# GNN edge-convolution kernel: node-table projection in the prologue rebuilt on a block-diagonal first-layer weight

A Trainium2 kernel in raw Bass, reviewed for correctness before it was run.

## The reference

~~~python
import numpy as np
import jax
import jax.numpy as jnp
def _softmax(x, axis=-1):
    return jax.nn.softmax(x, axis=axis)
def _gelu(x):
    return jax.nn.gelu(x, approximate=True)
def _silu(x):
    return jax.nn.silu(x)
def _sigmoid(x):
    return jax.nn.sigmoid(x)
def _layernorm(x, axis=-1, eps=1e-05):
    m = jnp.mean(x, axis=axis, keepdims=True)
    v = jnp.var(x, axis=axis, keepdims=True)
    return (x - m) / jnp.sqrt(v + eps)
def _scatter_add(tgt, idx, src, axis=0):
    return tgt.at[idx].add(src)
def _segment_sum(src, seg, n):
    return jax.ops.segment_sum(src, seg, n)
kernel_name = 'mk_gnn_preln_d1_gnn_r8_2806d4'
def setup_inputs(seed: int=0):
    np.random.seed(seed)
    _w = jnp.asarray
    def _rec_inputs():
        import jax
        import jax.numpy as jnp
        _gk = jax.random.key(seed)
        x = -0.000202 + 1 * jax.random.normal(jax.random.fold_in(_gk, 1), (12500, 64), jnp.float32)
        src = jax.random.randint(jax.random.fold_in(_gk, 2), (400000,), 0, 12500, jnp.int32)
        dst = jax.random.randint(jax.random.fold_in(_gk, 3), (400000,), 0, 12500, jnp.int32)
        _o = jnp.argsort(dst, stable=True)
        src = src[_o]
        dst = dst[_o]
        return (x, src, dst)
    x, src, dst = _rec_inputs()
    def _L0_gnn_setup():
        import jax, jax.numpy as jnp
        import numpy as np
        N_NODES = 12500
        N_EDGES = 200000
        IN_CH = 64
        OUT_CH = 64
        key = jax.random.key(seed)
        k1, k2, k3, k4 = jax.random.split(key, 4)
        x = jax.random.normal(k1, (N_NODES, IN_CH), dtype=jnp.float32)
        edge_index = jax.random.randint(k2, (2, N_EDGES), 0, N_NODES, dtype=jnp.int64)
        W1 = jax.random.normal(k3, (2 * IN_CH, OUT_CH), dtype=jnp.float32) * (1.0 / np.sqrt(2 * IN_CH))
        b1 = jnp.zeros((OUT_CH,), dtype=jnp.float32)
        W2 = jax.random.normal(k4, (OUT_CH, OUT_CH), dtype=jnp.float32) * (1.0 / np.sqrt(OUT_CH))
        b2 = jnp.zeros((OUT_CH,), dtype=jnp.float32)
        return {'x': x, 'edge_index': edge_index, 'W1': W1, 'b1': b1, 'W2': W2, 'b2': b2}
    _L0_gnn_all = _L0_gnn_setup()
    _L0_gnn_in = {k: v for k, v in _L0_gnn_all.items() if k in ('W1', 'b1', 'W2', 'b2')}
    del _L0_gnn_all
    return {'x': x, 'src': src, 'dst': dst, 'L0_gnn_W1': _L0_gnn_in['W1'], 'L0_gnn_b1': _L0_gnn_in['b1'], 'L0_gnn_W2': _L0_gnn_in['W2'], 'L0_gnn_b2': _L0_gnn_in['b2']}
def reference(x, src, dst, L0_gnn_W1, L0_gnn_b1, L0_gnn_W2, L0_gnn_b2):
    import jax
    import jax.numpy as jnp
    def _L0_gnn_ref(x, edge_index, W1, b1, W2, b2):
        import jax, jax.numpy as jnp
        import numpy as np
        N_NODES = 12500
        N_EDGES = 200000
        IN_CH = 64
        OUT_CH = 64
        src = edge_index[0]
        dst = edge_index[1]
        x_i = x[dst]
        x_j = x[src]
        feat = jnp.concatenate([x_i, x_j - x_i], axis=-1)
        h = jnp.maximum(feat @ W1 + b1, 0.0) @ W2 + b2
        out = jax.ops.segment_max(h, dst, num_segments=x.shape[0])
        return jnp.where(jnp.isneginf(out), 0.0, out)
    edge_index = jnp.stack([src, dst])
    h = jnp.maximum(_layernorm(x, axis=-1), 0.0)
    x = x + _L0_gnn_ref(h, edge_index, L0_gnn_W1, L0_gnn_b1, L0_gnn_W2, L0_gnn_b2)
    return x
_drawn_inputs = setup_inputs
def setup_inputs(seed=0):
    import zlib
    import numpy as np
    out = dict(_drawn_inputs(seed))
    spreads = {'L0_gnn_b1': (0.0, 0.1), 'L0_gnn_b2': (0.0, 0.1)}
    factors = {}
    for name, (base, spread) in spreads.items():
        noise = np.random.default_rng([zlib.crc32(name.encode()), seed]).standard_normal(out[name].shape)
        drawn = base * np.exp(spread * noise) if base else spread * noise
        out[name] = jnp.asarray(drawn.astype(out[name].dtype))
    for name, factor in factors.items():
        out[name] = (out[name] * factor).astype(out[name].dtype)
    return out
~~~

## The kernel before

This version failed with a data race:

~~~text
PsumBankConflict: PSUM bank conflict (core 0): PE WRITE(ps_m) and the earlier PE WRITE(ps_m) both use PSUM bank 3, partitions 0-31, and nothing orders them: the earlier instruction is PE instruction #7 and engine PE is only synchronized with PE instructions through #4. PSUM collision: two Tensor Engine matmuls from different row tiles (stationary operands at SBUF partitions 0 and 64, tiling mode 64x128) write the same PSUM bank quadrant (partitions 0-124 and 0-124) without ordering. The PE array runs different row tiles of one tiling mode concurrently; on trn2 this is NRT error 1004 (PSUM_COLLISION) at 4 or more fp32 columns per matmul and silently wrong sums at 1-2 columns. Order the two with a semaphore wait, or put them on different banks. (neuron-cc's scheduler fences such pairs, in a pass concourse does not run; Tile serializes the accesses to each PSUM bank.)
Prior Instruction I-3576 :  PE Matmult wait:S[ht_ready]>=1 out=[dt.float32@ps_m_set:[[1536, 125], [1, 128]]] in=[dt.float32@w1_cat_set:[[128, 64], [1, 128]], dt.float32@ht_set:[[512, 64], [1, 125]]] start_tensor_calc=True stop_tensor_calc=True tile_size=(64, 128) tile_position=(0, 0) 
Current Instruction I-3577 :  PE Matmult out=[dt.float32@ps_m_set+128:[[1536, 125], [1, 128]]] in=[dt.float32@w1_cat_set+8192:[[128, 64], [1, 128]], dt.float32@ht_set+32768:[[512, 64], [1, 125]]] start_tensor_calc=True stop_tensor_calc=True tile_size=(64, 128) tile_position=(64, 0) 
~~~

~~~python
from contextlib import ExitStack
import concourse.bass as bass
from concourse import mybir
F32 = mybir.dt.float32
BF16 = mybir.dt.bfloat16
I32 = mybir.dt.int32
U32 = mybir.dt.uint32
ALU = mybir.AluOpType
ACT = mybir.ActivationFunctionType
AX_X = mybir.AxisListType.X
FLT_MAX = 3.4028234663852886e38
EPS = 1e-5
P = 128
def edge_conv(nc, x, src, dst, W1, b1, W2, b2, out):
    N, C = x.shape
    E = src.shape[0]
    TILES = E // P
    CHUNK = 24
    RING = 10
    ITERS = TILES // (CHUNK * RING)
    CHUNKS = ITERS * RING
    TAIL = TILES - CHUNKS * CHUNK
    assert E == P * TILES and 0 < TAIL <= 8 and TAIL % 2 == 1
    W = CHUNK * C
    GROUP = 8
    GROUPS = CHUNK // GROUP
    NP = 125
    NJ = N // NP
    assert NP * NJ == N
    PIECES, PJ = 5, NJ // 5
    BLOCK = 640
    SAMPLES = E // BLOCK
    BLK_RING = 8
    BATCH = 10
    SEARCHES = NJ + 1
    BATCHES = [(a, min(a + BATCH, SEARCHES)) for a in range(0, SEARCHES, BATCH)]
    AE_RING = 5
    EARLY = 8
    ZW = 2500
    ZERO_DMAS = 8
    OUT_OF_RANGE = float(1 << 22)
    GATHER = 16 * CHUNK
    with ExitStack() as ctx:
        def sb(name, shape, dt=F32):
            return ctx.enter_context(nc.sbuf_tensor(name, shape, dt))
        def psum(name, shape, dt=F32):
            return ctx.enter_context(nc.psum_tensor(name, shape, dt))
        def sem(name):
            return ctx.enter_context(nc.semaphore(name))
        a_table = nc.dram_tensor("a_table", [N, C], F32).ap()
        b_table = nc.dram_tensor("b_table", [N, C], F32).ap()
        a_edges = nc.dram_tensor("a_edges", [E, C], F32).ap()
        states = nc.dram_tensor("states", [E, C], F32).ap()
        rows = sb("rows", [P, RING, W])
        a_fill = sb("a_fill", [P, AE_RING, W])
        state = sb("state", [P, 2, W])
        zt = sb("zt", [P, GROUPS, 512])
        src_idx = sb("src_idx", [P, RING, CHUNK], I32)
        same = sb("same", [P, TILES + CHUNK])
        keep = sb("keep", [P, 2, 2, CHUNK])
        dst_all = sb("dst_all", [P, TILES + 1], I32)
        xs = sb("xs", [P, NJ, C])
        a_rows = sb("a_rows", [P, NJ, C])
        squares = rows[:, RING - 2, 0:PJ * C]
        smp = rows[:, RING - 1, 0:SAMPLES]
        smp_f = rows[0:1, RING - 1, BLOCK:BLOCK + SAMPLES]
        ht = sb("ht", [P, 2, 256])
        blocks = a_fill[:, :, :].rearrange("p s w -> p (s w)").bitcast(I32)[:, 0:BLK_RING * BLOCK].rearrange(
            "p (s k) -> p s k", k=BLOCK)
        junk_act = zt[:, :, :].rearrange("p g w -> p (g w)").bitcast(mybir.dt.int8)
        junk_dve = sb("junk_dve", [P, 2, BLOCK], mybir.dt.int8)
        ones_row = sb("ones_row", [P, BLOCK], BF16)
        ident = sb("ident", [P, P])
        ones = sb("ones", [P, P])
        w1_raw = sb("w1_raw", [P, 2, C])
        w1_cat = sb("w1_cat", [P, 2, C])
        w2_diag = sb("w2_diag", [P, 2, C])
        b1_rows = sb("b1_rows", [P, C])
        b2_rows = sb("b2_rows", [P, C])
        smp_i = sb("smp_i", [1, SAMPLES], I32)
        nid_i = sb("nid_i", [P, SEARCHES], I32)
        nid = sb("nid", [P, SEARCHES])
        nid_half = sb("nid_half", [P, SEARCHES])
        sign1 = sb("sign1", [P, SEARCHES])
        blk2 = sb("blk2", [P, SEARCHES])
        blk_idx = sb("blk_idx", [P, SEARCHES], I32)
        below = sb("below", [P, SEARCHES])
        first = sb("first", [P, SEARCHES])
        empty = sb("empty", [P, NJ])
        first_idx = sb("first_idx", [P, NJ], I32)
        last_idx = sb("last_idx", [P, NJ], I32)
        tmp_n = sb("tmp_n", [P, NJ])
        stat = sb("stat", [P, PIECES, 5, PJ])
        eps = sb("eps", [P, 1])
        lane = sb("lane", [P, 12])
        lane_i = sb("lane_i", [P, 2], I32)
        diag = sb("diag", [P, 2, P])
        caps = sb("caps", [C, 2, P])
        carry = sb("carry", [C, P])
        carry_cap = sb("carry_cap", [C, P])
        head = sb("head", [P, C])
        head_new = sb("head_new", [P, C])
        ps_t = psum("ps_t", [P, GROUPS, 512])
        ps_m = psum("ps_m", [P, GROUPS, 512])
        ps_s = psum("ps_s", [P, 2, 512])
        x_loaded = [sem(f"x_loaded{q}") for q in range(PIECES)]
        weights_loaded = sem("weights_loaded")
        w2_loaded = sem("w2_loaded")
        samples_loaded = sem("samples_loaded")
        dst_loaded = sem("dst_loaded")
        zero_row_set = sem("zero_row_set")
        zeros_stored = sem("zeros_stored")
        w2_cleared = sem("w2_cleared")
        pool_const = sem("pool_const")
        pool_step = sem("pool_step")
        dve_step = sem("dve_step")
        fill_step = sem("fill_step")
        max_step = sem("max_step")
        samples_f = sem("samples_f")
        samples_bc = sem("samples_bc")
        samples_sb = sem("samples_sb")
        consts_set = sem("consts_set")
        level1_done = sem("level1_done")
        blk_ready = sem("blk_ready")
        blk_loaded = [sem(f"blk_loaded{s}") for s in range(BLK_RING)]
        blk_used = sem("blk_used")
        centred = sem("centred")
        squared = sem("squared")
        var_ready = sem("var_ready")
        sd_ready = sem("sd_ready")
        h_ready = sem("h_ready")
        ht_ps = sem("ht_ps")
        ht_ready = sem("ht_ready")
        ab_ps = sem("ab_ps")
        a_ready = sem("a_ready")
        b_ready = sem("b_ready")
        w1_ready = sem("w1_ready")
        b_stored = sem("b_stored")
        a_stored = sem("a_stored")
        scatter_ready = sem("scatter_ready")
        a_scattered = sem("a_scattered")
        lane_idx_ready = sem("lane_idx_ready")
        first_count = sem("first_count")
        fill_init = sem("fill_init")
        diag_ready = sem("diag_ready")
        caps_ps = sem("caps_ps")
        caps_ready = sem("caps_ready")
        same_ready = sem("same_ready")
        src_first = sem("src_first")
        chunk_open = sem("chunk_open")
        src_loaded = [sem(f"src_loaded{s}") for s in range(RING)]
        gathered = [sem(f"gathered{s}") for s in range(RING)]
        a_loaded = [sem(f"a_loaded{s}") for s in range(AE_RING)]
        a_free = sem("a_free")
        keep_ready = sem("keep_ready")
        z_ready = sem("z_ready")
        z_turned = sem("z_turned")
        relu_done = sem("relu_done")
        messages = sem("messages")
        state_ready = sem("state_ready")
        state_stored = [sem(f"state_stored{s}") for s in range(2)]
        last_turned = sem("last_turned")
        carry_ready = sem("carry_ready")
        carry_turned = sem("carry_turned")
        head_loaded = sem("head_loaded")
        head_ready = sem("head_ready")
        head_stored = sem("head_stored")
        maxima_preset = sem("maxima_preset")
        maxima = [sem(f"maxima{g}") for g in range(NJ // BATCH)]
        x_again = sem("x_again")
        out_ready = sem("out_ready")
        out_stored = sem("out_stored")
        x_nodes = x.rearrange("(p j) c -> p j c", p=NP)
        out_nodes = out.rearrange("(p j) c -> p j c", p=NP)
        a_nodes = a_table.rearrange("(p j) c -> p j c", p=NP)
        b_nodes = b_table.rearrange("(p j) c -> p j c", p=NP)
        src_lanes = src.rearrange("(p t) -> p t", p=P)
        dst_lanes = dst.rearrange("(p t) -> p t", p=P)
        dst_blocks = dst.rearrange("(b k) -> b k", k=BLOCK)
        a_lanes = a_edges.rearrange("(p t) c -> p (t c)", p=P)
        state_lanes = states.rearrange("(p t) c -> p (t c)", p=P)
        def at(index, column):
            return bass.IndirectOffsetOnAxis(ap=index[:, column:column + 1], axis=0)
        def pairs(tiles):
            return [(k, min(2, tiles - k)) for k in range(0, tiles, 2)]
        def groups(tiles):
            return [(g, min(GROUP, tiles - g * GROUP)) for g in range((tiles + GROUP - 1) // GROUP)]
        block = ctx.enter_context(nc.Block())
        @block.sync
        def _(sp):
            for q in range(PIECES):
                sp.dma_start(xs[0:NP, q * PJ:(q + 1) * PJ, :],
                             x_nodes[:, q * PJ:(q + 1) * PJ, :]).then_inc(x_loaded[q], 16)
            sp.dma_start(dst_all[:, 1:], dst_lanes).then_inc(dst_loaded, 16)
            sp.dma_start(src_idx[:, :, :].rearrange("p r k -> p (r k)"),
                         src_lanes[:, 0:RING * CHUNK]).then_inc(src_first, 16)
            sp.dma_start(b1_rows[0:NP, :], b1.rearrange("(o c) -> o c", o=1).to_broadcast((NP, C))
                         ).then_inc(weights_loaded, 16)
            sp.dma_start(b2_rows[0:NP, :], b2.rearrange("(o c) -> o c", o=1).to_broadcast((NP, C))
                         ).then_inc(weights_loaded, 16)
            sp.wait_ge(w2_cleared, 1)
            for h in range(2):
                sp.dma_start(w2_diag[h * C:(h + 1) * C, h, :], W2).then_inc(w2_loaded, 16)
            sp.wait_ge(zero_row_set, 1)
            reps = TILES * C // ZW
            for z in range(ZERO_DMAS):
                n = reps // ZERO_DMAS
                dst_ap = a_lanes[:, z * n * ZW:(z + 1) * n * ZW].rearrange("p (r w) -> p r w", w=ZW)
                zero = state[:, :, :].rearrange("p s w -> p (s w)")[:, 0:ZW].rearrange("p (o w) -> p o w", o=1)
                sp.dma_start(dst_ap, zero.to_broadcast((P, n, ZW))).then_inc(zeros_stored, 16)
                if z < PIECES:
                    sp.wait_ge(b_ready, (z + 1) * PJ // 4)
                    sp.dma_start(b_nodes[:, z * PJ:(z + 1) * PJ, :],
                                 xs[0:NP, z * PJ:(z + 1) * PJ, :]).then_inc(b_stored, 16)
                    sp.wait_ge(a_ready, (z + 1) * PJ // 4)
                    sp.dma_start(a_nodes[:, z * PJ:(z + 1) * PJ, :],
                                 a_rows[0:NP, z * PJ:(z + 1) * PJ, :]).then_inc(a_stored, 16)
            sp.wait_ge(b_stored, 16 * PIECES)
            sp.dma_start(xs[0:NP, :, :], x_nodes).then_inc(x_again, 16)
            sp.wait_ge(zeros_stored, 16 * ZERO_DMAS)
            sp.wait_ge(a_scattered, 16 * NJ)
            def load_a(c, k, tiles=CHUNK):
                sp.wait_ge(a_free, c + 1)
                sp.dma_start(a_fill[:, k % AE_RING, 0:tiles * C],
                             a_lanes[:, bass.ds(c * W, tiles * C)]).then_inc(a_loaded[k % AE_RING], 16)
            with sp.Fori(0, ITERS - 1) as i:
                for k in range(RING):
                    load_a(i * RING + k, k)
                    sp.wait_ge(gathered[k], (i + 1) * GATHER)
                    sp.dma_start(src_idx[:, k, :], src_lanes[:, bass.ds((i * RING + RING + k) * CHUNK, CHUNK)]
                                 ).then_inc(src_loaded[k], 16)
            for k in range(RING):
                load_a((ITERS - 1) * RING + k, k)
                if k == 0:
                    sp.wait_ge(gathered[0], ITERS * GATHER)
                    sp.dma_start(src_idx[:, 0, 0:TAIL], src_lanes[:, CHUNKS * CHUNK:TILES]
                                 ).then_inc(src_loaded[0], 16)
            load_a(CHUNKS, RING, TAIL)
            for g in range(NJ // BATCH):
                sp.wait_ge(out_ready, g + 1)
                sp.dma_start(out_nodes[:, g * BATCH:(g + 1) * BATCH, :],
                             a_rows[0:NP, g * BATCH:(g + 1) * BATCH, :]).then_inc(out_stored, 16)
            sp.wait_ge(out_stored, 16 * (NJ // BATCH))
        @block.gpsimd
        def _(pool):
            nc.gpsimd.iota(nid_i[0:NP, :], pattern=[[1, SEARCHES]], base=0, channel_multiplier=NJ).then_inc(pool_const, 1)
            nc.gpsimd.memset(ones[:, :], 1.0).then_inc(pool_step, 1)
            nc.gpsimd.memset(ident[:, :], 0.0).then_inc(pool_step, 1)
            nc.gpsimd.iota(lane_i[:, 0:1], pattern=[[0, 1]], base=-1, channel_multiplier=TILES).then_inc(pool_const, 1)
            pool.wait_ge(pool_step, 2)
            nc.gpsimd.affine_select(out=ident[:, :], in_=ident[:, :], compare_op=ALU.not_equal, fill=1.0, base=0,
                                    pattern=[[-1, P]], channel_multiplier=1).then_inc(pool_const, 1)
            def gather_chunk(slot, tiles=CHUNK):
                for t in range(tiles):
                    nc.gpsimd.indirect_dma_start(
                        out=rows[:, slot, t * C:(t + 1) * C], out_offset=None,
                        in_=b_table, in_offset=at(src_idx[:, slot, :], t)).then_inc(gathered[slot], 16)
            for j in range(SEARCHES):
                if j % BATCH == 0:
                    pool.wait_ge(blk_ready, j // BATCH + 1)
                if j >= BLK_RING:
                    pool.wait_ge(blk_used, j - BLK_RING + 1)
                nc.gpsimd.indirect_dma_start(
                    out=blocks[0:NP, j % BLK_RING, :], out_offset=None,
                    in_=dst_blocks, in_offset=at(blk_idx[0:NP, :], j)).then_inc(blk_loaded[j % BLK_RING], 16)
            pool.wait_ge(src_first, 16)
            pool.wait_ge(b_stored, 16 * PIECES)
            for c in range(EARLY):
                gather_chunk(c)
            pool.wait_ge(lane_idx_ready, 1)
            pool.wait_ge(a_stored, 16 * PIECES)
            pool.wait_ge(zeros_stored, 16 * ZERO_DMAS)
            nc.gpsimd.indirect_dma_start(
                out=a_fill[:, AE_RING - 1, W - C:W], out_offset=None,
                in_=a_table, in_offset=at(dst_all[:, :], 1)).then_inc(fill_init, 16)
            pool.wait_ge(scatter_ready, 1)
            for j in range(NJ):
                nc.gpsimd.indirect_dma_start(
                    out=a_edges, out_offset=at(first_idx[0:NP, :], j), in_=a_rows[0:NP, j, :], in_offset=None,
                    bounds_check=E - 1, oob_is_err=False).then_inc(a_scattered, 16)
            for c in range(EARLY, RING):
                gather_chunk(c)
            with pool.Fori(1, ITERS) as i:
                for k in range(RING):
                    pool.wait_ge(z_turned, (i * RING + k - RING + 1) * GROUPS)
                    pool.wait_ge(src_loaded[k], i * 16)
                    pool.sem_inc(chunk_open, 1)
                    gather_chunk(k)
            pool.wait_ge(z_turned, (CHUNKS - RING + 1) * GROUPS)
            pool.wait_ge(src_loaded[0], ITERS * 16)
            gather_chunk(0, TAIL)
            pool.wait_ge(state_stored[0], 16 * (CHUNKS // 2 + 1))
            pool.wait_ge(state_stored[1], 16 * (CHUNKS // 2))
            nc.gpsimd.indirect_dma_start(
                out=head[:, :], out_offset=None, in_=states, in_offset=at(lane_i, 1)).then_inc(head_loaded, 16)
            pool.wait_ge(head_ready, 1)
            nc.gpsimd.indirect_dma_start(
                out=states, out_offset=at(lane_i, 1), in_=head_new[:, :], in_offset=None).then_inc(head_stored, 16)
            pool.wait_ge(head_stored, 16)
            pool.wait_ge(maxima_preset, 1)
            for j in range(NJ):
                nc.gpsimd.indirect_dma_start(
                    out=a_rows[0:NP, j, :], out_offset=None, in_=states, in_offset=at(last_idx[0:NP, :], j),
                    bounds_check=E - 1, oob_is_err=False).then_inc(maxima[j // BATCH], 16)
        @block.scalar
        def _(act):
            act.dma_start(smp_i[:, :], dst_blocks[:, 0:1].rearrange("b o -> o b"),
                          allow_slow_non_contiguous=True).then_inc(samples_loaded, 16)
            act.dma_start(dst_all[1:P, 0:1], dst_lanes[0:P - 1, TILES - 1:TILES],
                          allow_slow_non_contiguous=True).then_inc(dst_loaded, 16)
            for h in range(2):
                act.dma_start(w1_raw[h * C:(h + 1) * C, :, :],
                              W1.rearrange("(h c) n -> c h n", h=2)).then_inc(weights_loaded, 16)
            def level1(a, b):
                for j in range(a, b):
                    if j >= 2:
                        act.wait_ge(level1_done, j - 1)
                    nc.scalar.activation(junk_act[0:NP, j % 2 * BLOCK:j % 2 * BLOCK + SAMPLES], smp[0:NP, :], ACT.Sign,
                                         scale=-1.0, bias=nid_half[0:NP, j:j + 1],
                                         accum_out=sign1[0:NP, j:j + 1]).then_inc(level1_done, 1)
            def square(q):
                act.wait_ge(centred, q + 1)
                if q >= 1:
                    act.wait_ge(var_ready, q)
                nc.scalar.activation(squares[0:NP, :], xs[0:NP, q * PJ:(q + 1) * PJ, :].rearrange("p j c -> p (j c)"),
                                     ACT.Square).then_inc(squared, 1)
            def deviation(q):
                act.wait_ge(var_ready, q + 1)
                nc.scalar.activation(stat[0:NP, q, 3, :], stat[0:NP, q, 2, :], ACT.Sqrt, scale=1.0 / C,
                                     bias=eps[0:NP, :]).then_inc(sd_ready, 1)
            def evacuate(g):
                if g < NJ // 4:
                    act.wait_ge(ht_ps, g + 1)
                    if g >= 2:
                        act.wait_ge(ab_ps, g - 1)
                    nc.scalar.activation(ht[:, g % 2, 0:2 * NP], ps_t[:, g % 2, 0:2 * NP], ACT.Relu).then_inc(ht_ready, 1)
                if g >= 1:
                    act.wait_ge(ab_ps, g)
                    nc.scalar.activation(xs[0:NP, 4 * (g - 1):4 * g, :],
                                         ps_m[0:NP, (g - 1) % 2, :].rearrange("p (j w) -> p j w", j=4)[:, :, C:2 * C],
                                         ACT.Copy).then_inc(b_ready, 1)
            act.wait_ge(consts_set, 1)
            act.wait_ge(samples_sb, 1)
            for n, (a, b) in enumerate(BATCHES):
                level1(a, b)
                if n < PIECES:
                    square(n)
                if 1 <= n <= PIECES:
                    deviation(n - 1)
            for g in range(NJ // 4 + 1):
                evacuate(g)
            act.wait_ge(level1_done, SEARCHES)
            act.wait_ge(lane_idx_ready, 1)
            nc.scalar.activation(junk_act[:, 0:TILES], dst_all[:, 1:], ACT.Sign, scale=-1.0, bias=lane[:, 0:1],
                                 accum_out=lane[:, 1:2]).then_inc(first_count, 1)
            def flags(c, k, tiles=CHUNK):
                now = same[:, bass.ds(c * CHUNK, CHUNK)]
                nc.scalar.activation(keep[:, k % 2, 0, :], now, ACT.Relu)
                nc.scalar.activation(keep[:, k % 2, 1, :], now, ACT.Copy, scale=FLT_MAX).then_inc(keep_ready, 1)
            def step(c, k, tiles=CHUNK):
                if tiles == CHUNK:
                    flags(c + 1, k + 1)
                for g, n in groups(tiles):
                    act.wait_ge(z_turned, c * GROUPS + g + 1)
                    full = n // 2 * P
                    last = nc.scalar.activation(zt[:, g, 0:full], ps_t[:, g, 0:full], ACT.Relu)
                    if n % 2:
                        last = nc.scalar.activation(zt[0:C, g, full:full + P], ps_t[0:C, g, full:full + P], ACT.Relu)
                    last.then_inc(relu_done, 1)
                act.wait_ge(state_ready, c + 1)
                act.dma_start(state_lanes[:, bass.ds(c * W, tiles * C)], state[:, k % 2, 0:tiles * C]
                              ).then_inc(state_stored[k % 2], 16)
            act.wait_ge(same_ready, 1)
            flags(0, 0)
            with act.Fori(0, ITERS) as i:
                for k in range(RING):
                    step(i * RING + k, k)
            step(CHUNKS, 0, TAIL)
            act.wait_ge(state_stored[0], 16 * (CHUNKS // 2 + 1))
            act.wait_ge(state_stored[1], 16 * (CHUNKS // 2))
        @block.tensor
        def _(pe):
            pe.wait_ge(samples_f, 1)
            pe.wait_ge(pool_const, 3)
            for a in range(0, SAMPLES, 512):
                b = min(SAMPLES, a + 512)
                last = nc.tensor.matmul(ps_s[0:NP, a // 512, 0:b - a], ones[0:1, 0:NP], smp_f[:, a:b], start=True, stop=True)
            last.then_inc(samples_bc, 1)
            def turn_h(g):
                if 4 * g % PJ == 0:
                    pe.wait_ge(h_ready, 4 * g // PJ + 1)
                if g >= 2:
                    pe.wait_ge(ht_ready, g - 1)
                for a in range(2):
                    last = nc.tensor.transpose(ps_t[:, g % 2, a * NP:(a + 1) * NP],
                                               xs[0:NP, 4 * g + 2 * a:4 * g + 2 * a + 2, :].rearrange("p j c -> p (j c)"),
                                               ident[0:NP, 0:NP])
                last.then_inc(ht_ps, 1)
            def products(g):
                pe.wait_ge(ht_ready, g + 1)
                if g >= 2:
                    pe.wait_ge(a_ready, g - 1)
                    pe.wait_ge(b_ready, g - 1)
                for j in range(4):
                    h = j % 2
                    last = nc.tensor.matmul(ps_m[0:NP, g % 2, j * P:(j + 1) * P],
                                            ht[h * C:(h + 1) * C, g % 2, (j // 2) * NP:(j // 2 + 1) * NP],
                                            w1_cat[h * C:(h + 1) * C, :, :].rearrange("p h n -> p (h n)"),
                                            start=True, stop=True)
                last.then_inc(ab_ps, 1)
            pe.wait_ge(w1_ready, 2)
            for g in range(NJ // 4 + 1):
                if g < NJ // 4:
                    turn_h(g)
                if g >= 1:
                    products(g - 1)
            pe.wait_ge(diag_ready, 1)
            for f in range(2):
                last = nc.tensor.matmul(ps_s[0:C, 0, f * P:(f + 1) * P], ones[:, 0:C], diag[:, f, :], start=True, stop=True)
            last.then_inc(caps_ps, 1)
            pe.wait_ge(w2_loaded, 32)
            pe.wait_ge(a_ready, NJ // 4)
            pe.wait_ge(b_ready, NJ // 4)
            w2_pair = w2_diag[:, :, :].rearrange("p h n -> p (h n)")
            def step(c, slot, tiles=CHUNK):
                pe.wait_ge(z_ready, c + 1)
                for g, n in groups(tiles):
                    for k, m in pairs(n):
                        t = g * GROUP + k
                        last = nc.tensor.transpose(ps_t[0:m * C, g, k * C:k * C + P],
                                                   rows[:, slot, t * C:(t + m) * C], ident[:, :])
                    last.then_inc(z_turned, 1)
                for g, n in groups(tiles):
                    pe.wait_ge(relu_done, c * GROUPS + g + 1)
                    for k, m in pairs(n):
                        last = nc.tensor.matmul(ps_m[:, g, k * C:(k + m) * C], zt[0:m * C, g, k * C:k * C + P],
                                                w2_pair[0:m * C, 0:m * C], start=True, stop=True)
                    last.then_inc(messages, 1)
            with pe.Fori(0, ITERS) as i:
                for k in range(RING):
                    step(i * RING + k, k)
            step(CHUNKS, 0, TAIL)
            pe.wait_ge(state_ready, CHUNKS + 1)
            pe.wait_ge(caps_ready, 1)
            nc.tensor.transpose(ps_s[0:C, 0, 0:P], state[:, 0, (TAIL - 1) * C:TAIL * C], ident[:, :]).then_inc(last_turned, 1)
            pe.wait_ge(carry_ready, 1)
            nc.tensor.transpose(ps_s[:, 1, 0:C], carry_cap[:, :], ident[0:C, 0:C]).then_inc(carry_turned, 1)
        @block.vector
        def _(dve):
            steps = [0]
            def link(instruction):
                steps[0] += 1
                instruction.then_inc(dve_step, 1)
                dve.wait_ge(dve_step, steps[0])
            nc.vector.memset(w2_diag[:, :, :], 0.0).then_inc(w2_cleared, 1)
            nc.vector.memset(state[:, :, :], 0.0).then_inc(zero_row_set, 1)
            nc.vector.memset(eps[:, :], EPS)
            nc.vector.memset(ones_row[:, :], 1.0)
            nc.vector.memset(same[:, TILES:], 0.0)
            nc.vector.memset(dst_all[0:1, 0:1], -1)
            dve.wait_ge(pool_const, 3)
            link(nc.vector.tensor_copy(nid[0:NP, :], nid_i[0:NP, :]))
            nc.vector.tensor_scalar(nid_half[0:NP, :], nid[0:NP, :], -0.5, None, ALU.add).then_inc(consts_set, 1)
            dve.wait_ge(samples_loaded, 16)
            nc.vector.tensor_copy(smp_f[:, :], smp_i[:, :]).then_inc(samples_f, 1)
            dve.wait_ge(samples_bc, 1)
            nc.vector.tensor_copy(smp[0:NP, :], ps_s[0:NP, :, :].rearrange("p s w -> p (s w)")[:, 0:SAMPLES]).then_inc(samples_sb, 1)
            dve.wait_ge(weights_loaded, 64)
            nc.vector.tensor_tensor(w1_cat[:, 0, :], w1_raw[:, 0, :], w1_raw[:, 1, :], ALU.subtract).then_inc(w1_ready, 1)
            nc.vector.tensor_copy(w1_cat[:, 1, :], w1_raw[:, 1, :]).then_inc(w1_ready, 1)
            def block_indices(n):
                a, b = BATCHES[n]
                dve.wait_ge(level1_done, b)
                link(nc.vector.tensor_scalar(blk2[0:NP, a:b], sign1[0:NP, a:b], float(SAMPLES - 2), 0.0, ALU.add, ALU.max))
                nc.vector.tensor_scalar(blk_idx[0:NP, a:b], blk2[0:NP, a:b], 0.5, None, ALU.mult).then_inc(blk_ready, 1)
            def piece(q):
                return xs[0:NP, q * PJ:(q + 1) * PJ, :]
            def spread(values):
                return values.rearrange("p (j o) -> p j o", o=1).to_broadcast((NP, PJ, C))
            def centre(q):
                dve.wait_ge(x_loaded[q], 16)
                s = stat[0:NP, q, :, :]
                link(nc.vector.tensor_reduce(s[:, 0, :], piece(q), AX_X, ALU.add))
                link(nc.vector.tensor_scalar(s[:, 1, :], s[:, 0, :], 1.0 / C, None, ALU.mult))
                nc.vector.tensor_tensor(piece(q), piece(q), spread(s[:, 1, :]), ALU.subtract).then_inc(centred, 1)
            def scale(q):
                s = stat[0:NP, q, :, :]
                dve.wait_ge(squared, q + 1)
                nc.vector.tensor_reduce(s[:, 2, :], squares[0:NP, :].rearrange("p (j c) -> p j c", c=C),
                                        AX_X, ALU.add).then_inc(var_ready, 1)
                dve.wait_ge(sd_ready, q + 1)
                link(nc.vector.reciprocal(s[:, 4, :], s[:, 3, :]))
                nc.vector.tensor_tensor(piece(q), piece(q), spread(s[:, 4, :]), ALU.mult).then_inc(h_ready, 1)
            for q in range(PIECES + 1):
                if q < PIECES:
                    block_indices(q)
                    centre(q)
                if q >= 1:
                    scale(q - 1)
            for n in range(PIECES, len(BATCHES)):
                block_indices(n)
            def count_block(j):
                dve.wait_ge(blk_loaded[j % BLK_RING], 16 * (j // BLK_RING + 1))
                if j >= 2:
                    dve.wait_ge(blk_used, j - 1)
                nc.vector.scalar_tensor_tensor(junk_dve[0:NP, j % 2, :], blocks[0:NP, j % BLK_RING, :], nid[0:NP, j:j + 1],
                                               ones_row[0:NP, :], ALU.is_lt, ALU.mult,
                                               accum_out=below[0:NP, j:j + 1]).then_inc(blk_used, 1)
            for g in range(NJ // 4):
                dve.wait_ge(ab_ps, g + 1)
                nc.vector.tensor_tensor(a_rows[0:NP, 4 * g:4 * g + 4, :],
                                        ps_m[0:NP, g % 2, :].rearrange("p (j w) -> p j w", j=4)[:, :, 0:C],
                                        b1_rows[0:NP, :].rearrange("p (o c) -> p o c", o=1).to_broadcast((NP, 4, C)),
                                        ALU.add).then_inc(a_ready, 1)
                for j in range(2 * g, 2 * g + 2):
                    count_block(j)
            for j in range(NJ // 2, SEARCHES):
                count_block(j)
            dve.wait_ge(blk_used, SEARCHES)
            link(nc.vector.scalar_tensor_tensor(first[0:NP, :], blk2[0:NP, :], BLOCK / 2.0, below[0:NP, :], ALU.mult, ALU.add))
            link(nc.vector.tensor_tensor(empty[0:NP, :], first[0:NP, 0:NJ], first[0:NP, 1:SEARCHES], ALU.is_equal))
            nc.vector.scalar_tensor_tensor(first_idx[0:NP, :], empty[0:NP, :], OUT_OF_RANGE, first[0:NP, 0:NJ],
                                           ALU.mult, ALU.add).then_inc(scatter_ready, 1)
            link(nc.vector.tensor_scalar(tmp_n[0:NP, :], first[0:NP, 1:SEARCHES], -1.0, 0.0, ALU.add, ALU.max))
            nc.vector.scalar_tensor_tensor(last_idx[0:NP, :], empty[0:NP, :], OUT_OF_RANGE, tmp_n[0:NP, :],
                                           ALU.mult, ALU.add)
            dve.wait_ge(dst_loaded, 32)
            nc.vector.tensor_scalar(lane[:, 0:1], dst_all[:, 1:2], 0.5, None, ALU.add).then_inc(lane_idx_ready, 1)
            link(nc.vector.tensor_tensor(same[:, 0:TILES], dst_all[:, 1:], dst_all[:, 0:TILES], ALU.is_equal))
            link(nc.vector.tensor_tensor(lane[:, 2:3], dst_all[:, 1:2], dst_all[:, TILES:TILES + 1], ALU.is_equal))
            link(nc.vector.tensor_tensor(lane[:, 3:4], lane[:, 2:3], same[:, 0:1], ALU.mult))
            dve.wait_ge(pool_const, 3)
            nc.vector.tensor_scalar(diag[:, 0, :], ident[:, :], same[:, 0:1], None, ALU.mult)
            nc.vector.tensor_scalar(diag[:, 1, :], ident[:, :], lane[:, 3:4], None, ALU.mult).then_inc(diag_ready, 1)
            dve.wait_ge(diag_ready, 1)
            nc.vector.tensor_scalar(same[:, 0:TILES], same[:, 0:TILES], 2.0, -1.0, ALU.mult, ALU.add).then_inc(same_ready, 1)
            dve.wait_ge(caps_ps, 1)
            link(nc.vector.tensor_scalar(caps[:, :, :].rearrange("p f q -> p (f q)"), ps_s[0:C, 0, 0:2 * P],
                                         2.0, -1.0, ALU.mult, ALU.add))
            link(nc.vector.tensor_scalar(caps[:, :, :], caps[:, :, :], FLT_MAX, None, ALU.mult))
            dve.wait_ge(first_count, 1)
            link(nc.vector.tensor_scalar(lane[:, 4:5], lane[:, 1:2], float(TILES), 0.5, ALU.add, ALU.mult))
            link(nc.vector.tensor_copy(lane[:, 5:6], lane_i[:, 0:1]))
            nc.vector.tensor_tensor(lane_i[:, 1:2], lane[:, 4:5], lane[:, 5:6], ALU.add).then_inc(caps_ready, 1)
            dve.wait_ge(zeros_stored, 16 * ZERO_DMAS)
            nc.vector.memset(state[:, 1, W - C:W], -FLT_MAX).then_inc(a_free, AE_RING - 1)
            dve.wait_ge(a_scattered, 16 * NJ)
            nc.vector.tensor_scalar(a_rows[0:NP, :, :], b2_rows[0:NP, :].rearrange("p (o c) -> p o c", o=1)
                                    .to_broadcast((NP, NJ, C)), -1.0, None, ALU.mult).then_inc(maxima_preset, 1)
            dve.wait_ge(fill_init, 16)
            dve.wait_ge(a_free, AE_RING - 1)
            def step(c, k, i, tiles=CHUNK):
                slot, half = k % AE_RING, k % 2
                fill_before, max_before = c * CHUNK, c * CHUNK
                dve.wait_ge(a_loaded[slot], (i * 2 + k // AE_RING + 1) * 16)
                dve.wait_ge(keep_ready, c + 1)
                for t in range(tiles):
                    if t == 0:
                        before = a_fill[:, (slot - 1) % AE_RING, W - C:W]
                    else:
                        before = a_fill[:, slot, (t - 1) * C:t * C]
                        dve.wait_ge(fill_step, fill_before + t)
                    here = a_fill[:, slot, t * C:(t + 1) * C]
                    fill = nc.vector.scalar_tensor_tensor(here, before, keep[:, half, 0, t:t + 1], here, ALU.mult, ALU.add)
                    fill.then_inc(fill_step, 1)
                    if t == 0:
                        dve.wait_ge(fill_step, fill_before + 1)
                        dve.sem_inc(a_free, 1)
                dve.wait_ge(fill_step, fill_before + tiles)
                dve.wait_ge(gathered[k % RING], i * GATHER + 16 * tiles)
                now = rows[:, k % RING, 0:tiles * C]
                nc.vector.tensor_tensor(now, now, a_fill[:, slot, 0:tiles * C], ALU.add).then_inc(z_ready, 1)
                dve.wait_ge(state_stored[half], (i * (RING // 2) + k // 2) * 16)
                for t in range(tiles):
                    g, r = divmod(t, GROUP)
                    if r == 0:
                        dve.wait_ge(messages, c * GROUPS + g + 1)
                    if t == 0:
                        before = state[:, 1 - half, W - C:W]
                    else:
                        before = state[:, half, (t - 1) * C:t * C]
                        dve.wait_ge(max_step, max_before + t)
                    best = nc.vector.scalar_tensor_tensor(state[:, half, t * C:(t + 1) * C], before,
                                                          keep[:, half, 1, t:t + 1], ps_m[:, g, r * C:(r + 1) * C],
                                                          ALU.min, ALU.max)
                    best.then_inc(max_step, 1)
                dve.wait_ge(max_step, max_before + tiles)
                dve.sem_inc(state_ready, 1)
            with dve.Fori(0, ITERS) as i:
                for k in range(RING):
                    step(i * RING + k, k, i)
            step(CHUNKS, RING, ITERS, TAIL)
            dve.wait_ge(last_turned, 1)
            nc.vector.memset(carry[:, 0:1], -FLT_MAX)
            link(nc.vector.tensor_tensor_scan(carry[:, 1:P], caps[:, 1, 0:P - 1], ps_s[0:C, 0, 0:P - 1], -FLT_MAX,
                                              ALU.min, ALU.max))
            nc.vector.tensor_tensor(carry_cap[:, :], carry[:, :], caps[:, 0, :], ALU.min).then_inc(carry_ready, 1)
            dve.wait_ge(carry_turned, 1)
            dve.wait_ge(head_loaded, 16)
            nc.vector.tensor_tensor(head_new[:, :], head[:, :], ps_s[:, 1, 0:C], ALU.max).then_inc(head_ready, 1)
            dve.wait_ge(x_again, 16)
            for g in range(NJ // BATCH):
                dve.wait_ge(maxima[g], 16 * BATCH)
                part = a_rows[0:NP, g * BATCH:(g + 1) * BATCH, :]
                link(nc.vector.tensor_tensor(part, part, b2_rows[0:NP, :].rearrange("p (o c) -> p o c", o=1)
                                             .to_broadcast((NP, BATCH, C)), ALU.add))
                nc.vector.tensor_tensor(part, part, xs[0:NP, g * BATCH:(g + 1) * BATCH, :], ALU.add).then_inc(out_ready, 1)
_INS = ["x", "src", "dst", "L0_gnn_W1", "L0_gnn_b1", "L0_gnn_W2", "L0_gnn_b2"]
def kernel(**inputs):
    import numpy as _np
    import concourse.bacc as _bacc
    from concourse import mybir as _mybir
    from concourse.bass_utils import run_bass_kernel_spmd as _run
    nc = _bacc.Bacc("TRN2", target_bir_lowering=False, num_devices=1)
    arrays, args = {}, []
    for name in _INS:
        a = _np.ascontiguousarray(inputs[name])
        arrays[f"in_{name}_dram"] = a
        args.append(nc.dram_tensor(f"in_{name}_dram", a.shape, _mybir.dt.from_np(a.dtype), kind="ExternalInput").ap())
    shape = arrays["in_x_dram"].shape
    args.append(nc.dram_tensor("out_dram", shape, _mybir.dt.float32, kind="ExternalOutput").ap())
    edge_conv(nc, *args)
    r = _run(nc, [arrays], core_ids=[0])
    return r.results[0]["out_dram"]
~~~

## The change

The change replaces four half-height matmuls per group of four nodes with two full-height ones. A zero-filled `w1_diag` holds `[W1a - W1b | W1b]` once for each half of the partitions, so one 128-row product projects two nodes without using separate row tiles of the PE array. The column order in `ps_m` stays as it was, so the evacuations into `a_rows` and `xs` need no change. `w1_ready` now counts four writes.

~~~diff
--- before.py
+++ after.py
@@ -72,9 +72,9 @@
         ones_row = sb("ones_row", [P, BLOCK], BF16)
         ident = sb("ident", [P, P])
         ones = sb("ones", [P, P])
         w1_raw = sb("w1_raw", [P, 2, C])
-        w1_cat = sb("w1_cat", [P, 2, C])
+        w1_diag = sb("w1_diag", [P, 2, 2, C])
         w2_diag = sb("w2_diag", [P, 2, C])
         b1_rows = sb("b1_rows", [P, C])
         b2_rows = sb("b2_rows", [P, C])
         smp_i = sb("smp_i", [1, SAMPLES], I32)
@@ -400,16 +400,13 @@
                 pe.wait_ge(ht_ready, g + 1)
                 if g >= 2:
                     pe.wait_ge(a_ready, g - 1)
                     pe.wait_ge(b_ready, g - 1)
-                for j in range(4):
-                    h = j % 2
-                    last = nc.tensor.matmul(ps_m[0:NP, g % 2, j * P:(j + 1) * P],
-                                            ht[h * C:(h + 1) * C, g % 2, (j // 2) * NP:(j // 2 + 1) * NP],
-                                            w1_cat[h * C:(h + 1) * C, :, :].rearrange("p h n -> p (h n)"),
-                                            start=True, stop=True)
+                for a in range(2):
+                    last = nc.tensor.matmul(ps_m[0:NP, g % 2, a * 2 * P:(a + 1) * 2 * P], ht[:, g % 2, a * NP:(a + 1) * NP],
+                                            w1_diag[:, :, :, :].rearrange("p h w n -> p (h w n)"), start=True, stop=True)
                 last.then_inc(ab_ps, 1)
-            pe.wait_ge(w1_ready, 2)
+            pe.wait_ge(w1_ready, 4)
             for g in range(NJ // 4 + 1):
                 if g < NJ // 4:
                     turn_h(g)
                 if g >= 1:
@@ -454,8 +451,9 @@
                 dve.wait_ge(dve_step, steps[0])
             nc.vector.memset(w2_diag[:, :, :], 0.0).then_inc(w2_cleared, 1)
             nc.vector.memset(state[:, :, :], 0.0).then_inc(zero_row_set, 1)
             nc.vector.memset(eps[:, :], EPS)
+            link(nc.vector.memset(w1_diag[:, :, :, :], 0.0))
             nc.vector.memset(ones_row[:, :], 1.0)
             nc.vector.memset(same[:, TILES:], 0.0)
             nc.vector.memset(dst_all[0:1, 0:1], -1)
             dve.wait_ge(pool_const, 3)
@@ -465,10 +463,13 @@
             nc.vector.tensor_copy(smp_f[:, :], smp_i[:, :]).then_inc(samples_f, 1)
             dve.wait_ge(samples_bc, 1)
             nc.vector.tensor_copy(smp[0:NP, :], ps_s[0:NP, :, :].rearrange("p s w -> p (s w)")[:, 0:SAMPLES]).then_inc(samples_sb, 1)
             dve.wait_ge(weights_loaded, 64)
-            nc.vector.tensor_tensor(w1_cat[:, 0, :], w1_raw[:, 0, :], w1_raw[:, 1, :], ALU.subtract).then_inc(w1_ready, 1)
-            nc.vector.tensor_copy(w1_cat[:, 1, :], w1_raw[:, 1, :]).then_inc(w1_ready, 1)
+            for h in range(2):
+                half = slice(h * C, (h + 1) * C)
+                nc.vector.tensor_tensor(w1_diag[half, h, 0, :], w1_raw[half, 0, :], w1_raw[half, 1, :],
+                                        ALU.subtract).then_inc(w1_ready, 1)
+                nc.vector.tensor_copy(w1_diag[half, h, 1, :], w1_raw[half, 1, :]).then_inc(w1_ready, 1)
             def block_indices(n):
                 a, b = BATCHES[n]
                 dve.wait_ge(level1_done, b)
                 link(nc.vector.tensor_scalar(blk2[0:NP, a:b], sign1[0:NP, a:b], float(SAMPLES - 2), 0.0, ALU.add, ALU.max))
~~~

## The check

The check is the build for the chip, then a run in the instruction-level simulator with its race detector on. The run must end, and the outputs must be finite and agree with the reference within bounds. The ways it can end:

A. it passes
B. a data race: two accesses to the same memory (SBUF, PSUM or DRAM) that nothing orders, a PSUM bank conflict among them
C. a semaphore race: a wait that different increments can meet, or an increment or clear that is not ordered with a wait and can change what the wait sees
D. deadlock or hang: instructions wait on each other for ever, whether the build finds the cycle, the simulator stops, or the run times out
E. NaN or inf turns up in an output or on the way
F. wrong values: finite, but they differ from the reference by more than the check allows
G. a read of memory that was never written or still holds another tile's data, or an access out of bounds
H. the build refuses the kernel: no space, an operand or instruction that the hardware rules do not allow, or a check of the builder such as low-precision accumulation
I. the chip stops the program with an error

## The review, before the run

**New weight tile.** DVE zeroes `w1_diag` under `link(...)`, which waits for its own completion, so the later partial writes are ordered after it. Four writes each increment `w1_ready`, and PE has `pe.wait_ge(w1_ready, 4)`. Both inputs of the subtract start at the same partition, 0 or 64. Safe.

**Layout.** The output column is `a*256 + h*128 + w*64 + n`, which is `j = 2a + h`. This matches both readers' `"p (j w) -> p j w", j=4` views. K is 128, M is 125 and N is 256, and two outputs fill one 2 KiB bank. Both matmuls use the full row tile, so the reported PE/PE conflict is gone.

**SBUF.** The tensors sum to about 209,400 bytes per partition against roughly 212,992 usable. The 512 added bytes fit.

**`ps_m` in the prologue, the least trusted place.**
- DVE does `dve.wait_ge(ab_ps, g + 1)` and reads `ps_m[0:NP, g % 2, :]`, columns `0:C` of each node.
- ACT, in `evacuate(g + 1)`, does `act.wait_ge(ab_ps, g + 1)` and reads the same bank and partitions, columns `C:2 * C`.
- Both are released by the same PE increment. ACT waits on neither `a_ready` nor anything else DVE increments after its read, and DVE does not wait on `b_ready`. PE waits on both, two groups later.
- So a ScalarE read and a VectorE read of one bank and quadrant are unordered. The Trainium skill's page "PSUM — Partial Sum Buffer" says this pair collides even on disjoint columns, reads against reads included.
- The earlier error was reported per bank and partitions 0-31, so the detector works at that granularity. The old run stopped inside the first `products`, before either read, so this pair has never been tested. It comes up right after the first `ab_ps`.

**Other PSUM use.**
- In the main loop ACT alone reads `ps_t` and DVE alone reads `ps_m`.
- PE rewrites `ps_t` after `relu_done`, and rewrites `ps_m` after `z_ready`, which follows the previous chunk's last max. Safe.
- `ps_s` is shared only by PE and DVE, ordered by `samples_bc`, `diag_ready`, `caps_ps`, `caps_ready`, `last_turned`, `carry_ready` and `carry_turned`.

**Double buffers.**
- `ht` and `ps_t` in the prologue are gated by `ab_ps` and `ht_ready` two groups back.
- `keep`, `zt`, `state`, `rows` and `src_idx` are gated by `state_ready`, `z_turned`, `state_stored` and `gathered`.
- `a_free` starts at 4, and each chunk adds one after its first fill has read the previous slot. Safe.

**Tail counts.** DVE calls `step(CHUNKS, RING, ITERS, TAIL)`, so `k = 10` and `i = 13`.
- The wait `(i * 2 + k // AE_RING + 1) * 16` becomes (26 + 2 + 1) * 16 = 464.
- SP loads slot 0 24 times in its loop, twice in the peeled round and once for the tail. That is 27 loads, or 432.
- The wait on `state_stored[0]` likewise becomes 70 * 16, while only 65 stores precede it.
- The tail therefore cannot proceed: DVE blocks, and PE, ACT, Pool and SP wait behind it. With `k = 0` the counts would be 27 and 65 and would match.
- This is a certain hang if the run gets that far. It lies after 130 chunks, long after the prologue reads.

**Numerics.** The layernorm, the `W1a - W1b` split, forward fill by `keep`, max capped with `FLT_MAX`, and the `-b2` preset for empty nodes agree with the reference. Nothing points to NaN or wrong values before the stop.

**Which comes first.** The deadlock rules out a pass. The remaining question is whether the detector flags read against read between ACT and DVE. Its bank-and-quadrant wording and the chip's rule suggest that it does. If not, the run hangs in the tail.

Chances: A 1%, B 64%, C 1%, D 31%, E 0.5%, F 0.5%, G 0.5%, H 1%, I 0.5%.

Forecast: B

## The result

The version failed with a data race.

~~~text
PsumBankConflict: PSUM bank conflict (core 0): Activation READ(ps_m) and the earlier DVE READ(ps_m) both use PSUM bank 3, partitions 0-31, and nothing orders them: the earlier instruction is DVE instruction #68 and engine Activation is only synchronized with DVE instructions through #53. Two engines may not access one 2048-byte PSUM bank within the same 32-partition quadrant at the same time, reads included and whether or not their bytes overlap (here partitions 0-124 on DVE and 0-124 on Activation): the bank is one single-ported RAM per partition and the hardware does not arbitrate. On trn2 the NEFF runs to completion and NRT reports TRAINIUM_NC_ERROR_TYPE_PSUM_COLLISION (NRT_EXEC_COMPLETED_WITH_ERR, code 1004), a colliding read can return corrupted data and a colliding Activation or DVE write is mostly dropped; measured for every pairing of a PE write, an Activation read or write and a DVE read or write in one block, clean across quadrants and across banks. Order the two with a semaphore wait, or put them on different banks. (neuron-cc's scheduler fences such pairs, in a pass concourse does not run; Tile serializes the accesses to each PSUM bank.)
Prior Instruction I-4305 : DVE TensorTensor wait:S[ab_ps]>=1 out=[dt.float32@a_rows_set:[[6400, 125], [1, 256]]] in=[dt.float32@ps_m_set:[[1536, 125], [128, 4], [1, 64]], dt.float32@b1_rows_set:[[64, 125], [0, 4], [1, 64]]] op=AluOpType.add  update:S[a_ready]++1
Current Instruction I-3123 : ACT Activation wait:S[ab_ps]>=1 out=[dt.float32@xs_set:[[6400, 125], [1, 256]]] in=[dt.float32@ps_m_set+64:[[1536, 125], [128, 4], [1, 64]], 0, 1, 0] func=ActivationFunctionType.Copy  update:S[b_ready]++1
~~~

## The repair

A later version passed the same check. Against the failing version:

~~~diff
--- before.py
+++ after.py
@@ -335,7 +335,7 @@
                         act.wait_ge(ab_ps, g - 1)
                     nc.scalar.activation(ht[:, g % 2, 0:2 * NP], ps_t[:, g % 2, 0:2 * NP], ACT.Relu).then_inc(ht_ready, 1)
                 if g >= 1:
-                    act.wait_ge(ab_ps, g)
+                    act.wait_ge(a_ready, g)
                     nc.scalar.activation(xs[0:NP, 4 * (g - 1):4 * g, :],
                                          ps_m[0:NP, (g - 1) % 2, :].rearrange("p (j w) -> p j w", j=4)[:, :, C:2 * C],
                                          ACT.Copy).then_inc(b_ready, 1)
@@ -590,7 +590,7 @@
             with dve.Fori(0, ITERS) as i:
                 for k in range(RING):
                     step(i * RING + k, k, i)
-            step(CHUNKS, RING, ITERS, TAIL)
+            step(CHUNKS, 0, ITERS, TAIL)
             dve.wait_ge(last_turned, 1)
             nc.vector.memset(carry[:, 0:1], -FLT_MAX)
             link(nc.vector.tensor_tensor_scan(carry[:, 1:P], caps[:, 1, 0:P - 1], ps_s[0:C, 0, 0:P - 1], -FLT_MAX,
~~~

## Which parts matter

Each of these was run through the same check:

- only the part of the repair at lines 338 to 338 (from `act.wait_ge(ab_ps, g)`) of the failing version: deadlocked ("DeadlockException: Deadlock detected! / simulate(): machine quiescent with 25 timeline(s) still parked — deadlock: /   core 0 I-2576: parked on SemWait { wait: SyncWait { sync_type: semaphore, id: 188, ant_name: Some("state_stored0"), wait_mode: sem_ge_imm, wait_value: Some(1056), wait_reg: None }, receive_overhead_ns: 8 }")
- only the part of the repair at lines 593 to 593 (from `step(CHUNKS, RING, ITERS, TAIL)`) of the failing version: failed with a data race, as before

## Why

**The fault.** In the prologue two engines read the same `ps_m` bank after the same event.

- VectorE, in the loop `for g in range(NJ // 4)`, does `dve.wait_ge(ab_ps, g + 1)` and reads `ps_m[0:NP, g % 2, :]`, columns `0:C` of each node, into `a_rows`. It then increments `a_ready`.
- ScalarE, in `evacuate(g)`, does `act.wait_ge(ab_ps, g)` and reads `ps_m[0:NP, (g - 1) % 2, :]`, columns `C:2 * C`, into `xs`. It then increments `b_ready`.

For the first group both waits are `ab_ps>=1`. PE meets them with one increment, after the first `products(0)`. ScalarE does not wait for `a_ready` there, and VectorE does not wait for `b_ready`. PE waits for both, in `products(g)`, before it rewrites the bank two groups later.

**The message.** `ps_t` takes three banks (`GROUPS` is 3), so `ps_m` starts at bank 3. That is the bank reported.

Both instructions printed carry `wait:S[ab_ps]>=1`. Their outputs start at offset 0 of `a_rows_set` and `xs_set`, and one reads from `ps_m_set`, the other from `ps_m_set+64`. So this is group 0 on both engines. The columns are disjoint, but the rule applies to the bank and quadrant, and partitions 0-124 touch all four quadrants.

**The repair of the race.** The line becomes `act.wait_ge(a_ready, g)`. VectorE's add increments `a_ready` when it completes, so ScalarE's read of group `g - 1` starts after VectorE's read of that group. The PE write is still covered, because that add waited for `ab_ps` to reach `g`. The opposite direction was already ordered. VectorE's read of group `g` follows `ab_ps`, which PE raises only after `b_ready` reached `g - 1`. This orders the accesses, so it is a cure and does not merely silence the check.

**The second fault, hidden behind the first.** With only the wait repaired, the run deadlocked. The cause is `step(CHUNKS, RING, ITERS, TAIL)`, where `k = 10` and `i = 13`:

- `dve.wait_ge(a_loaded[slot], (i * 2 + k // AE_RING + 1) * 16)` asks for 29 * 16 = 464. SP loads slot 0 24 times in its loop, twice in the peeled round and once for the tail. That is 27 loads, or 432.
- Later in the same step the `state_stored[half]` wait would ask for 70 * 16 = 1120, with 65 * 16 = 1040 available.

The deadlock message shows a wait on `state_stored0` for 1056, which is 16 * 66. Two places in the code ask for that value: Pool, after `gather_chunk(0, TAIL)`, and ACT, after its own tail step. ACT cannot have reached its copy. The 66th store is ACT's tail `dma_start`, which comes after its waits on `z_turned` and `state_ready`. PE turns the tail only after `z_ready` reaches 131, and VectorE's add that gives the 131st comes after its wait on `a_loaded`. So by the code the parked wait is Pool's, behind ACT, PE and VectorE in that chain. VectorE waits for an increment that no engine ever issues, so this is a shortage and not a cycle.

With `step(CHUNKS, 0, ITERS, TAIL)` the waits become 27 * 16 = 432 and 65 * 16 = 1040. Slot, half and the gather count stay as they were.

**What the part runs decide.** The tail line alone leaves the data race as it was. The wait line alone ends in the deadlock. Both are needed, and only the wait line answers the reported failure.

**What has no part in it.** Both faulty lines stand unchanged in the version before. The `w1_diag` rebuild removed the earlier PE/PE conflict, and the run then got as far as these reads.

**Not settled.** The printed deadlock text does not show VectorE's own parked wait. That it stops at 464 follows from the counts.

## On a chip

The Trainium skill's page "PSUM — Partial Sum Buffer" reports that ScalarE and VectorE reads overlapping in one bank and quadrant raise `PSUM_COLLISION` (status 1004), disjoint columns included, and that colliding reads mostly return wrong data. One increment releases both reads here, so they can overlap, though no chip run is shown. By the code's counts, the tail wait could not be met on a chip either.

## The review in hindsight

The review forecast B and named the pair that the tool reported. The deciding step was: "Both are released by the same PE increment. ACT waits on neither `a_ready` nor anything else DVE increments after its read, and DVE does not wait on `b_ready`." It then applied the rule by bank and quadrant, so the disjoint columns did not clear the pair. It also saw that the earlier run had stopped before either read took place.

It found the second fault by counting 464 against 432, and 70 stores against 65, and placed it after the race. The run with only the wait repaired confirms the deadlock. The 1056 it prints fits the review's statement that Pool waits behind DVE.

The one soft spot is the doubt over "whether the detector flags read against read between ACT and DVE", which left 31% on a deadlock. The review had already cited the rule that counts reads against reads.

## What to carry to other kernels

When one engine's increment releases two other engines, check whether both then touch the same PSUM bank and quadrant. Two reads of disjoint columns still need an order. A wait on the other reader's completion semaphore gives it in one direction, so check also what orders the other direction when the bank is used again. When a conflict is repaired, review the code after the old stopping point as if new, because the run that stopped there has not tested it. When a loop body is called once more as a tail, recompute each wait with the tail's arguments and count the increments that exist.
